# Start-up of the adaLN and attention block: first layer norm, transposed activations, first weight splits and load order spread over more engines and PSUM banks

A Trainium2 kernel in raw Bass, reviewed for correctness before it was run.

## The reference

~~~python
import numpy as np
import jax
import jax.numpy as jnp
def _softmax(x, axis=-1):
    return jax.nn.softmax(x, axis=axis)
def _gelu(x):
    return jax.nn.gelu(x, approximate=True)
def _silu(x):
    return jax.nn.silu(x)
def _sigmoid(x):
    return jax.nn.sigmoid(x)
def _layernorm(x, axis=-1, eps=1e-05):
    m = jnp.mean(x, axis=axis, keepdims=True)
    v = jnp.var(x, axis=axis, keepdims=True)
    return (x - m) / jnp.sqrt(v + eps)
def _scatter_add(tgt, idx, src, axis=0):
    return tgt.at[idx].add(src)
def _segment_sum(src, seg, n):
    return jax.ops.segment_sum(src, seg, n)
kernel_name = 'mk_adaln_d1_jaxref_r8_4e1b55'
def setup_inputs(seed: int=0):
    np.random.seed(seed)
    _w = jnp.asarray
    def _L0_attn_setup():
        import jax, jax.numpy as jnp
        import numpy as np
        H, KV, HD, HID = (32, 8, 128, 512)
        THETA, FACTOR, HI_FF, LO_FF, ORIG_MAX = (500000.0, 8.0, 4.0, 1.0, 1024)
        def _llama3_inv_freq():
            inv = 1.0 / THETA ** (np.arange(0, HD, 2, dtype=np.float64) / HD)
            wavelen = 2.0 * np.pi / inv
            low_wl = ORIG_MAX / LO_FF
            high_wl = ORIG_MAX / HI_FF
            smooth = (ORIG_MAX / wavelen - LO_FF) / (HI_FF - LO_FF)
            scaled = np.where(wavelen > low_wl, inv / FACTOR, inv)
            mid = (wavelen <= low_wl) & (wavelen >= high_wl)
            scaled = np.where(mid, (1 - smooth) * inv / FACTOR + smooth * inv, scaled)
            return scaled.astype(np.float32)
        def _rope_cos_sin(T):
            inv = _llama3_inv_freq()
            pos = np.arange(T, dtype=np.float32)
            freqs = pos[:, None] * inv[None, :]
            emb = np.concatenate([freqs, freqs], axis=-1)
            return (jnp.asarray(np.cos(emb)), jnp.asarray(np.sin(emb)))
        def _rotate_half(x):
            x1, x2 = jnp.split(x, 2, axis=-1)
            return jnp.concatenate([-x2, x1], axis=-1)
        key = jax.random.key(seed)
        ks = jax.random.split(key, 5)
        s = 1.0 / np.sqrt(HID)
        return {'x': jax.random.normal(ks[0], (1, 256, HID), jnp.float32), 'wq': jax.random.normal(ks[1], (HID, H * HD), jnp.float32) * s, 'wk': jax.random.normal(ks[2], (HID, KV * HD), jnp.float32) * s, 'wv': jax.random.normal(ks[3], (HID, KV * HD), jnp.float32) * s, 'wo': jax.random.normal(ks[4], (H * HD, HID), jnp.float32) * s}
    _L0_attn_in = _L0_attn_setup()
    def _L0_ffn_setup():
        import jax, jax.numpy as jnp
        import numpy as np
        RANKS = (8, 16, 32, 64)
        TOPK = 1
        SCALING = 1.0 / 4
        key = jax.random.key(seed)
        ks = jax.random.split(key, 7)
        D_IN, D_OUT, MAX_R, N_RANKS = (512, 512, 64, len(RANKS))
        B_, S_ = (4, 256)
        return {'hidden_states': jax.random.normal(ks[0], (B_, S_, D_IN), jnp.float32), 'W': jax.random.normal(ks[1], (D_OUT, D_IN), jnp.float32) * 0.02, 'b': jax.random.normal(ks[2], (D_OUT,), jnp.float32) * 0.02, 'A': jax.random.normal(ks[3], (MAX_R, D_IN), jnp.float32) * 0.02, 'B': jnp.zeros((D_OUT, MAX_R), jnp.float32) + jax.random.normal(ks[4], (D_OUT, MAX_R), jnp.float32) * 0.02, 'gate_w': jax.random.normal(ks[5], (N_RANKS, D_IN), jnp.float32) * 0.02, 'gate_b': jax.random.normal(ks[6], (N_RANKS,), jnp.float32) * 0.02}
    _L0_ffn_in = _L0_ffn_setup()
    _L0_c = _w((lambda *s: np.random.randn(*s).astype(np.float32) * 0.05)(1, 512))
    _L0_wmod = _w((lambda *s: np.random.randn(*s).astype(np.float32) * 0.05)(512, 6 * 512) * 512 ** (-0.5))
    _d = {'L0_attn_x': _L0_attn_in['x'], 'L0_attn_wq': _L0_attn_in['wq'], 'L0_attn_wk': _L0_attn_in['wk'], 'L0_attn_wv': _L0_attn_in['wv'], 'L0_attn_wo': _L0_attn_in['wo'], 'L0_ffn_W': _L0_ffn_in['W'], 'L0_ffn_b': _L0_ffn_in['b'], 'L0_ffn_A': _L0_ffn_in['A'], 'L0_ffn_B': _L0_ffn_in['B'], 'L0_ffn_gate_w': _L0_ffn_in['gate_w'], 'L0_ffn_gate_b': _L0_ffn_in['gate_b'], 'L0_c': _L0_c, 'L0_wmod': _L0_wmod}
    _x0 = _d['L0_attn_x']
    _d['L0_attn_x'] = jax.random.normal(jax.random.fold_in(jax.random.key(seed), 1), (1, 1024, 512), dtype=_x0.dtype)
    del _x0
    return _d
def reference(L0_attn_x, L0_attn_wq, L0_attn_wk, L0_attn_wv, L0_attn_wo, L0_ffn_W, L0_ffn_b, L0_ffn_A, L0_ffn_B, L0_ffn_gate_w, L0_ffn_gate_b, L0_c, L0_wmod):
    def _L0_attn_ref(x, wq, wk, wv, wo):
        import jax, jax.numpy as jnp
        import numpy as np
        H, KV, HD, HID = (32, 8, 128, 512)
        THETA, FACTOR, HI_FF, LO_FF, ORIG_MAX = (500000.0, 8.0, 4.0, 1.0, 1024)
        def _llama3_inv_freq():
            inv = 1.0 / THETA ** (np.arange(0, HD, 2, dtype=np.float64) / HD)
            wavelen = 2.0 * np.pi / inv
            low_wl = ORIG_MAX / LO_FF
            high_wl = ORIG_MAX / HI_FF
            smooth = (ORIG_MAX / wavelen - LO_FF) / (HI_FF - LO_FF)
            scaled = np.where(wavelen > low_wl, inv / FACTOR, inv)
            mid = (wavelen <= low_wl) & (wavelen >= high_wl)
            scaled = np.where(mid, (1 - smooth) * inv / FACTOR + smooth * inv, scaled)
            return scaled.astype(np.float32)
        def _rope_cos_sin(T):
            inv = _llama3_inv_freq()
            pos = np.arange(T, dtype=np.float32)
            freqs = pos[:, None] * inv[None, :]
            emb = np.concatenate([freqs, freqs], axis=-1)
            return (jnp.asarray(np.cos(emb)), jnp.asarray(np.sin(emb)))
        def _rotate_half(x):
            x1, x2 = jnp.split(x, 2, axis=-1)
            return jnp.concatenate([-x2, x1], axis=-1)
        B, T, _ = x.shape
        q = (x @ wq).reshape(B, T, H, HD).transpose(0, 2, 1, 3)
        k = (x @ wk).reshape(B, T, KV, HD).transpose(0, 2, 1, 3)
        v = (x @ wv).reshape(B, T, KV, HD).transpose(0, 2, 1, 3)
        cos, sin = _rope_cos_sin(T)
        q = q * cos + _rotate_half(q) * sin
        k = k * cos + _rotate_half(k) * sin
        rep = H // KV
        k = jnp.repeat(k, rep, axis=1)
        v = jnp.repeat(v, rep, axis=1)
        scores = jnp.einsum('bhtd,bhsd->bhts', q, k) * (1.0 / np.sqrt(HD))
        mask = jnp.tril(jnp.ones((T, T), dtype=bool))
        scores = jnp.where(mask, scores, -jnp.inf)
        att = jax.nn.softmax(scores, axis=-1)
        out = jnp.einsum('bhts,bhsd->bhtd', att, v)
        out = out.transpose(0, 2, 1, 3).reshape(B, T, H * HD)
        return out @ wo
    def _L0_ffn_ref(hidden_states, W, b, A, B, gate_w, gate_b):
        import jax, jax.numpy as jnp
        import numpy as np
        RANKS = (8, 16, 32, 64)
        TOPK = 1
        SCALING = 1.0 / 4
        bsz, seq, d_in = hidden_states.shape
        out = jnp.einsum('bsd,od->bso', hidden_states, W) + b
        x = hidden_states.reshape(-1, d_in)
        scores = x @ gate_w.T + gate_b
        probs = jax.nn.softmax(scores, axis=-1)
        routing_weights, selected = jax.lax.top_k(probs, TOPK)
        routing_weights = routing_weights / jnp.sum(routing_weights, axis=-1, keepdims=True)
        lora_outputs = jnp.stack([x @ A[:r, :].T @ B[:, :r].T for r in RANKS], axis=1)
        sel = jnp.take_along_axis(lora_outputs, selected[:, :, None], axis=1)
        final = jnp.sum(sel * routing_weights[:, :, None], axis=1)
        return out + final.reshape(bsz, seq, -1)
    x = L0_attn_x
    mod = (_silu(L0_c) @ L0_wmod).reshape(L0_c.shape[0], 6, 1, -1)
    sa, ca, ga, sb, cb, gb = (mod[:, 0], mod[:, 1], mod[:, 2], mod[:, 3], mod[:, 4], mod[:, 5])
    ga = (2 * (ga >= 0) - 1) * jnp.maximum(jnp.abs(ga), 0.25)
    gb = (2 * (gb >= 0) - 1) * jnp.maximum(jnp.abs(gb), 0.25)
    h = _layernorm(x, axis=-1) * (1 + ca) + sa
    x = x + ga * _L0_attn_ref(h, L0_attn_wq, L0_attn_wk, L0_attn_wv, L0_attn_wo)
    h = _layernorm(x, axis=-1) * (1 + cb) + sb
    x = x + gb * _L0_ffn_ref(h, L0_ffn_W, L0_ffn_b, L0_ffn_A, L0_ffn_B, L0_ffn_gate_w, L0_ffn_gate_b)
    return x
_drawn_inputs = setup_inputs
def setup_inputs(seed=0):
    import zlib
    import numpy as np
    out = dict(_drawn_inputs(seed))
    spreads = {}
    factors = {'L0_ffn_b': 8.0,
     'L0_ffn_A': 4.572,
     'L0_ffn_B': 4.578,
     'L0_ffn_gate_w': 7.443,
     'L0_ffn_gate_b': 8.0}
    for name, (base, spread) in spreads.items():
        noise = np.random.default_rng([zlib.crc32(name.encode()), seed]).standard_normal(out[name].shape)
        drawn = base * np.exp(spread * noise) if base else spread * noise
        out[name] = jnp.asarray(drawn.astype(out[name].dtype))
    for name, factor in factors.items():
        out[name] = (out[name] * factor).astype(out[name].dtype)
    return out
~~~

## The kernel before

This version passed the check below.

Parts that the change does not touch are left out, as marked.

~~~python
from contextlib import ExitStack
import numpy as np
import concourse.bass as bass
from concourse import mybir
from concourse.alu_op_type import AluOpType as ALU
ACT = mybir.ActivationFunctionType
AX_X = mybir.AxisListType.X
F32 = mybir.dt.float32
F32R = mybir.dt.float32r
P = 128
T = 1024
NT = T // P
D = 512
KC = D // P
HEADS, KV_HEADS, HD = 32, 8, 128
GROUPS = KV_HEADS
R = HEADS // KV_HEADS
HALF = 512
SCALE = 1.0 / float(np.sqrt(HD))
EPS = 1e-5
MASKED = -3.0e38
RANKS = (8, 16, 32, 64)
NR = len(RANKS)
MAX_R = RANKS[-1]
AG = MAX_R + NR
# ... lines 26 to 43 left out
def rank_columns():
    return np.tile(np.concatenate([RANKS, np.arange(MAX_R), [-0.5]]).astype(np.float32), (P, 1))
# ... lines 46 to 166 left out
ROW_START = (0, 4, 7, 9)
TURNS = ((0, (0,)), (1, (0, 1)), (2, (0, 1)), (2, (2,)), (3, (0, 1)), (3, (2, 3)))
def head_number(h, at, ahead=0):
    return R * (at.g + ahead) + h
LAST = R * GROUPS - 1
# ... lines 172 to 195 left out
def adaln_block(nc, x, wq, wk, wv, wo, ffn_w, ffn_b, ffn_a, ffn_bb, gate_w, gate_b, c, wmod, out):
    N = Numbers()
# ... lines 198 to 201 left out
    v_rows = nc.dram_tensor("v_rows", (4, P, 2 * P), F32).ap()
    p_rows = nc.dram_tensor("p_rows", (P, 10 * P), F32).ap()
    with ExitStack() as ctx:
        sb = lambda name, shape, dt=F32: ctx.enter_context(nc.sbuf_tensor(name, shape, dt))
        sem = lambda name: ctx.enter_context(nc.semaphore(name))
# ... lines 207 to 237 left out
        S = ctx.enter_context(nc.psum_tensor("scores", [P, 4, HALF], F32))
        TB = ctx.enter_context(nc.psum_tensor("transposed", [P, 2, HALF], F32))
        ACC = ctx.enter_context(nc.psum_tensor("accumulators", [P, 2, HALF], F32))
# ... lines 241 to 277 left out
        PIECES = {0: [256], 1: [256], 2: [384], 3: [512], 4: [384, 256], 5: [512, 256], 6: [512, 384], 7: [512, 512]}
        SCORES_BEFORE = {0: (1, 6), 1: (1, 6), 2: (1, 7), 3: (1, 7), 4: (0, 1), 5: (0, 3), 6: (0, 4), 7: (0, 5)}
        def pt_of(i, part, hi):
            js = parts(i)[part]
            n = len(js)
# ... lines 283 to 286 left out
            return buf[:, at:at + 3 * (n - 1) + 1:3, :]
        def pt_row(j, half, hi):
            if half == 0:
                buf = pa_hi if hi else pa_lo
# ... lines 291 to 310 left out
        def row_bank(j):
            return TB[:, N.slot("t", ("e", j), G7), 0:(4 - j) * P].rearrange("p (l a r) -> p l a r", a=4, r=32)
        def x_tile(t):
            return (qc, qr)[t // 2][:, t % 2, :] if t < 4 else p_large[:, (t - 4) // 2, (t % 2) * D:(t % 2 + 1) * D]
        def f32(ap):
# ... lines 316 to 318 left out
        W_FIRST = [("k", 0), ("q", 0), ("v", 0)]
        W_GROUP = [("q", 1), ("q", 2), ("wo", 0), ("q", 3), ("wo", 1), ("wo", 2)]
        W_LATE = [("q", 0), ("k", 0), ("v", 0), ("wo", 3)]
        W_PER = len(W_GROUP) + len(W_LATE)
        def w_number(what, at, ahead=0):
            if what in W_GROUP:
                base = len(W_FIRST) + W_GROUP.index(what) + 1 + W_PER * (at.g + ahead)
# ... lines 326 to 331 left out
            return base if at.turn is None else base + at.turn * W_PER
        def w_slot(what, at, ahead=0):
            return (w_number(what, Group(at.g), ahead) - 1) % 2
        def stage_count(what, at, ahead=0):
            n = w_number(what, Group(at.g), ahead)
            value = 16 * ((n + 1) // 2)
# ... lines 338 to 344 left out
        tm_hi = lambda s: h_hi[0:MAX_R, 3, D + P * s:D + P * (s + 1)]
        tm_lo = lambda s: h_lo[0:MAX_R, 3, D + P * s:D + P * (s + 1)]
        fw_in = trig[:].rearrange("p a (b n) -> p (a b) n", b=2)
        ag_in = turned[0:AG, 0:D]
        fb_in = turned[:, D:D + KC * MAX_R].rearrange("p (k n) -> p k n", k=KC)
        ag_t = vt[:, 0:KC * AG].rearrange("p (k n) -> p k n", k=KC)
        tm = lambda s: vt[:, 512 + MAX_R * s:512 + MAX_R * (s + 1)]
        tm_f = lambda s: vt[:, 768 + MAX_R * s:768 + MAX_R * (s + 1)]
        xn2 = lambda s: p_small[:, D * s:D * (s + 1)]
        h2_f = lambda s: trig[:, s, 0:D]
        f_tmp = lambda s: trig[:, s, D:T]
        ffn_bias = qc[:, 0, :]
        G7 = Group(GROUPS - 1)
        block = ctx.enter_context(nc.Block())
        @block.sync
        def _(sp):
            x_v = x[0].rearrange("(t p) d -> t p d", p=P)
            wmod_v = wmod.rearrange("(k p) n -> p k n", p=P)
            sp.dma_start(silu[:, 0, :], c.rearrange("o (k p) -> p (o k)", p=P), allow_slow_non_contiguous=True).then_inc(c_in, 16)
            sp.dma_start(ranks[:], ranks_c).then_inc(ranks_in, 16)
            sp.dma_start(ident[:], ident_c).then_inc(ident_in, 16)
            for t in range(NT):
                if t < KC:
                    sp.dma_start(mod_w[:, t, :], wmod_v[:, t, 0:2 * D]).then_inc(mod_in[t], 16)
                sp.dma_start(x_tile(t), x_v[t]).then_inc(x_in[t], 16)
            weights = {"q": (wq, R), "k": (wk, 1), "v": (wv, 1)}
            def load(what, at, ahead=0):
                kind, r = what
                s = w_slot(what, at, ahead)
                need(sp, w_lo, back_of(w_number(what, at, ahead), 2))
                if kind == "wo":
                    src = wo[bass.ds(((at.index + ahead) * R + r) * HD, HD), :]
                    dst = stage[:, s, :]
                else:
                    w, per = weights[kind]
                    src = w.rearrange("(k p) n -> p k n", p=P)[:, :, bass.ds(((at.index + ahead) * per + r) * HD, HD)]
                    dst = stage[:, s, :].rearrange("p (k n) -> p k n", k=KC)
                sp.dma_start(dst, src).then_inc(stage_in[s], 16)
            def turn_columns(n):
                sp.wait_ge(p_turned, turn_count(n, 3))
                if n:
                    sp.wait_ge(columns_in, 64 * n)
                sp.dma_start(p_rows, turned[:]).then_inc(rows_out, 16)
                sp.wait_ge(rows_out, 16 * (n + 1))
                if n:
                    sp.wait_ge(a_full, N.of[("a", ("pva", (n - 1) % R), (n - 1) // R)])
                src = p_rows.rearrange("(a c) (b m) -> b c a m", a=4, b=4)
                for b in range(4):
                    sp.dma_start(f32(pa_blocks(pa_lo)[32 * b:32 * b + 32]), src[b]).then_inc(columns_in, 16)
            def turn_value_rows(at):
                sp.wait_ge(a_taken, N.value("a", ("v", 1), at))
                if at.g:
                    sp.wait_ge(v_in, 64 * at.g)
                rows = vt[:].rearrange("p (b m) -> p b m", b=4)
                for a in range(4):
                    sp.dma_start(v_rows[a].rearrange("(b c) m -> c b m", b=4), rows[32 * a:32 * a + 32]).then_inc(v_out, 16)
                sp.wait_ge(v_out, 64 * (at.g + 1))
                if at.g:
                    sp.wait_ge(a_full, N.value("a", ("pvb", R - 1), at, -1))
                for a in range(4):
                    sp.dma_start(f32(v_lo[:, :, 32 * a:32 * a + 32]),
                                 v_rows[a].rearrange("p (j r) -> p j r", r=32)).then_inc(v_in, 16)
            g0 = Group(0)
            load(("k", 0), g0)
            load(("q", 0), g0)
            sp.dma_start(trig[:], trig_c).then_inc(tab_in, 16)
            load(("v", 0), g0)
            sp.dma_start(turned[:, 0:T], mask_c).then_inc(mask_in, 16)
            sp.wait_ge(a_full, N.value("a", ("mod", "ca"), g0))
            sp.dma_start(mod_w, wmod_v[:, :, 3 * D:5 * D]).then_inc(mod_in[0], 16)
            load(("q", 1), g0)
            turn_value_rows(g0)
            turn_columns(0)
            sp.wait_ge(a_full, N.value("a", ("mod", "sb"), g0))
            sp.dma_start(mod_w[:, :, 0:D], wmod_v[:, :, 2 * D:3 * D]).then_inc(mod_in[1], 16)
            sp.wait_ge(a_full, N.value("a", ("mod", "cb"), g0))
            sp.dma_start(mod_w[:, :, D:2 * D], wmod_v[:, :, 5 * D:6 * D]).then_inc(mod_in[2], 16)
            load(("q", 2), g0)
            load(("wo", 0), g0)
            sp.wait_ge(a_full, N.value("a", ("mod", "gb"), g0))
            sp.dma_start(y[:], x[0].rearrange("(t p) d -> p t d", p=P)).then_inc(y_in, 16)
            for g in range(GROUPS):
# ... lines 427 to 443 left out
                else:
                    load(("wo", 3), at)
                    sp.wait_ge(r_sum, N.value("r", ("q", (3, 1)), G7))
                    sp.wait_ge(a_taken, N.value("a", ("q", (3, 1)), G7))
                    sp.dma_start(fw_in, ffn_w.rearrange("(o p) i -> p o i", p=P)).then_inc(f_in, 16)
                if g + 1 < GROUPS:
# ... lines 450 to 461 left out
        def _(pe):
            def scores(h, i, at):
                back, tile = SCORES_BEFORE[i]
                hb, ahead = (h, 0) if not back else before(h, at)
# ... lines 466 to 504 left out
                else:
                    first, second = (N.value("t", (h, 7, part), at, ahead) for part in range(2))
                    steps = [(t_hi, first, hi_lo[:2], range(4)), (t_lo, first, hi_lo[2:], range(4)),
                             (t_lo, second, hi_lo, range(4, 8))]
                for done, count, products, keys in steps:
                    pe.wait_ge(done, count)
                    for v, hi in products:
                        for j in keys:
                            c0, pt = pt_row(j, half, hi)
                            mm = nc.tensor.matmul(acc[:, c0:HALF], v[:, j, :], pt, start=(hi and v is v_hi and j == 0),
                                                  stop=(not hi and j == 4 * half + 3))
                mm.then_inc(a_full, 1)
            def project(name, at, ahead=0):
                kind, which = name
                head, half = which if kind == "q" else (0, which)
                bank_free(name, at, ahead)
                pe.wait_ge(w_lo, w_number((kind, head), at, ahead))
                w, w_rest = {"q": (wq_hi, wq_lo), "k": (wk_hi, wk_lo), "v": (wv_hi, wv_lo)}[kind]
                acc = ACC[:, N.slot("a", name, at, ahead), :]
                n = 0
                for a, b in ((w, h_hi), (w, h_lo), (w_rest, h_hi)):
                    for k in range(KC):
                        mm = nc.tensor.matmul(acc, a[:, k, :], b[:, k, half * HALF:(half + 1) * HALF],
                                              start=(n == 0), stop=(n == 3 * KC - 1))
                        n += 1
                mm.then_inc(a_full, 1)
            def project_out(t, at, ahead):
                name = ("wo", t)
                need(pe, a_taken, N.last("a", at, (name, ahead, 2), ((("pva", "pvb")[t // 4], R - 1), ahead, 0)))
                pe.wait_ge(w_lo, w_number(("wo", R - 1), at, ahead))
                acc = ACC[:, N.slot("a", name, at, ahead), :]
                n = 0
                for a, b in ((o_hi, wo_hi), (o_hi, wo_lo), (o_lo, wo_hi)):
                    for r in range(R):
# ... lines 539 to 541 left out
                mm.then_inc(a_full, 1)
            def modulation(m, at):
                name = ("mod", m)
                bank_free(name, at, 0)
                acc = ACC[:, N.slot("a", name, at), :]
                if m in ("first", "second"):
                    pe.wait_ge(a_taken, N.value("a", ("mod", "ca" if m == "first" else "cb"), at))
                    for n in range(2 * KC):
                        mm = nc.tensor.matmul(acc[:, n:n + 1], vt[0:1, n * P:(n + 1) * P], ident[0:1, 0:1],
# ... lines 551 to 561 left out
                mm.then_inc(a_full, 1)
            def fill(h, place, at):
                for what, which, ahead in fillers(h, place, at.first):
                    if what == "wo":
# ... lines 566 to 570 left out
            def front(h, at):
                hb, ahead = before(h, at)
                scores(h, 0, at)
                scores(h, 1, at)
                fill(h, 1, at)
                scores(h, 2, at)
                if h or not at.first:
                    transposes(hb, 7, at, ahead)
                scores(h, 3, at)
                if h or not at.first:
                    weighted(hb, 1, at, ahead)
            def back(h, at):
                scores(h, 4, at)
                fill(h, 2, at)
                scores(h, 5, at)
                fill(h, 3, at)
                fill(h, 4, at)
                transposes(h, 4, at)
                scores(h, 6, at)
                transposes(h, 5, at)
                scores(h, 7, at)
                fill(h, 5, at)
                transposes(h, 6, at)
                weighted(h, 0, at)
            g0 = Group(0)
            pe.wait_ge(silu_done, 1)
            for k in range(KC):
                pe.wait_ge(mod_in[k], 16)
                for n, m in enumerate(("sa", "ca")):
                    mm = nc.tensor.matmul(ACC[0:1, N.slot("a", ("mod", m), g0), :], silu[:, 3, k:k + 1],
                                          mod_w[:, k, n * D:(n + 1) * D], start=(k == 0), stop=(k == KC - 1))
                    if k == KC - 1:
                        mm.then_inc(a_full, 1)
            pe.wait_ge(ident_in, 16)
            for half in range(2):
                for k in range(KC):
                    if k == 0:
                        pe.wait_ge(xn_done, 4 * (half + 1))
                    if half:
                        pe.wait_ge(h_done, k + 1)
                    for t in range(4):
                        mm = nc.tensor.transpose(S[:, k, t * P:(t + 1) * P],
                                                 x_tile(4 * half + t)[:, k * P:(k + 1) * P], ident[:])
                    mm.then_inc(xt_full, 1)
                    if half == 0 and k == 1:
                        modulation("first", g0)
            pe.wait_ge(h_done, KC)
            project(("k", 0), g0)
            project(("q", (0, 0)), g0)
            pe.wait_ge(h_done, 2 * KC)
            project(("q", (0, 1)), g0)
            project(("k", 1), g0)
            project(("v", 0), g0)
            project(("v", 1), g0)
            for h in range(R - 1):
                front(h, g0)
                back(h, g0)
            front(R - 1, g0)
            for g in range(1, GROUPS):
                at = Group(g)
                back(R - 1, Group(g - 1))
                for h in range(R - 1):
                    front(h, at)
# ... lines 634 to 694 left out
            def kept_ranks(t):
                pe.wait_ge(f_tm, t + 1)
                nc.tensor.transpose(TB[0:MAX_R, t % 2, 2 * P:3 * P], tm(t % 2), ident[:]).then_inc(f_tmt, 1)
            def dense(t):
                s = t % 2
# ... lines 700 to 731 left out
        def _(act):
# ... lines 733 to 736 left out
            def transposed_hi(h, i, at, ahead=0):
                for part, js in enumerate(parts(i)):
                    name = (h, i, part)
                    need(act, t_full, N.value("t", name, at, ahead))
                    src = TB[:, N.slot("t", name, at, ahead), 0:len(js) * P].rearrange("p (a b) -> p a b", b=P)
                    nc.scalar.activation(pt_of(i, part, True), src, ACT.Copy).then_inc(t_hi, 1)
            def early_hi(h, at):
                n = head_number(h, at)
                act.wait_ge(columns_in, 64 * (n + 1))
                nc.scalar.activation(pa_blocks(pa_hi), f32(pa_blocks(pa_lo)), ACT.Copy).then_inc(pa_hi_done, 1)
            def value_hi(at):
                act.wait_ge(v_in, 64 * (at.g + 1))
                nc.scalar.activation(v_hi[:], f32(v_lo[:]), ACT.Copy).then_inc(v_hi_done, 1)
            def output_hi(h, half, at, ahead=0):
                name = (("pva", "pvb")[half], h)
                need(act, a_full, N.value("a", name, at, ahead))
                nc.scalar.activation(o_hi[:, h, half * HALF:(half + 1) * HALF],
                                     ACC[:, N.slot("a", name, at, ahead), :], ACT.Copy).then_inc(a_hi, 1)
            def swap_halves(name, at, ahead=0):
                need(act, a_full, N.value("a", name, at, ahead))
# ... lines 757 to 759 left out
                nc.scalar.activation(dst[0:HD // 2, :], acc[HD // 2:HD, :], ACT.Copy)
                nc.scalar.activation(dst[HD // 2:HD, :], acc[0:HD // 2, :], ACT.Copy).then_inc(a_swapped, 1)
            def rotated_hi(name, at, ahead=0):
                kind, which = name
# ... lines 764 to 767 left out
                nc.scalar.activation(dst[:, half * HALF:(half + 1) * HALF], qc[:, N.slot("r", name, at, ahead), :],
                                     ACT.Copy).then_inc(r_hi, 1)
            def split_hi(what, at, ahead=0):
                kind, r = what
                s = w_slot(what, at, ahead)
# ... lines 773 to 775 left out
                else:
                    act.wait_ge(stage_in[s], stage_count(what, at, ahead))
                if kind == "wo":
                    last_use = (("wo", NT - 1), ahead - 1)
# ... lines 780 to 783 left out
                dst = wo_hi[:, r, :] if kind == "wo" else dst[:].rearrange("p k n -> p (k n)")
                nc.scalar.activation(dst, stage[:, s, :], ACT.Copy).then_inc(w_hi, 1)
            def fill(h, place, at, jobs=slice(None)):
                for what, which, ahead in fillers(h, place, at.first)[jobs]:
                    if what in "qk":
# ... lines 789 to 833 left out
                exp(h, 7, at)
                if last:
                    fill(h, 5, at, slice(0, 1))
                if h in (0, 3):
                    early_hi(h, at)
                fill(h, 5, at, slice(1 if last else 0, None))
                if last:
                    rotated_hi(("k", 0), at, 1)
                transposed_hi(h, 6, at)
                if last:
                    split_hi(("wo", 3), at)
            g0 = Group(0)
            act.wait_ge(c_in, 16)
            nc.scalar.activation(silu[:, 1, :], silu[:, 0, :], ACT.Exp, scale=-1.0).then_inc(silu_done_exp, 1)
            for t in range(NT):
                act.wait_ge(ln_stat, t + 1)
                nc.scalar.activation(x_tile(t), x_tile(t), ACT.Identity, bias=shift[:, t:t + 1],
                                     scale=rstd[:, t:t + 1]).then_inc(xn_done, 1)
                if t == 3:
                    for n, m in enumerate(("sa", "ca")):
                        number = N.value("a", ("mod", m), Group(0))
                        act.wait_ge(a_full, number)
                        nc.scalar.activation(vt[0:1, n * D:(n + 1) * D], ACC[0:1, N.slot("a", ("mod", m), Group(0)), :],
                                             ACT.Copy).then_inc(a_taken, 1)
            act.wait_ge(a_taken, N.value("a", ("mod", "first"), g0))
            def h_high(n):
                half, k = divmod(n, KC)
                act.wait_ge(h_f32, n + 1)
                nc.scalar.activation(h_hi[:, k, half * HALF:(half + 1) * HALF], S[:, k, :], ACT.Copy).then_inc(h_hi_done, 1)
            for n in range(2 * KC):
                k = n % KC
                act.wait_ge(xt_full, n + 1)
                nc.scalar.activation(S[:, k, :], S[:, k, :], ACT.Identity, bias=modc[:, 0, k:k + 1],
                                     scale=modc[:, 1, k:k + 1]).then_inc(h_f32, 1)
                if n >= 1:
                    h_high(n - 1)
                if n in (4, 5):
                    split_hi(W_FIRST[n - 4], g0)
            h_high(2 * KC - 1)
            swap_halves(("k", 0), g0)
            swap_halves(("q", (0, 0)), g0)
            rotated_hi(("k", 0), g0)
            split_hi(W_FIRST[2], g0)
            swap_halves(("q", (0, 1)), g0)
            rotated_hi(("q", (0, 0)), g0)
            swap_halves(("k", 1), g0)
            rotated_hi(("q", (0, 1)), g0)
            rotated_hi(("k", 1), g0)
            for h in range(R - 1):
                front(h, g0)
                back(h, g0)
            front(R - 1, g0)
            for g in range(1, GROUPS):
                at = Group(g)
                back(R - 1, Group(g - 1))
# ... lines 889 to 891 left out
                front(R - 1, at)
            def weight_hi(name, dst, rows=P, cols=D):
                act.wait_ge(a_full, N.value("a", name, G7))
                nc.scalar.activation(dst, ACC[0:rows, N.slot("a", name, G7), 0:cols], ACT.Copy).then_inc(f_whi, 1)
            def early_row_hi(j):
                act.wait_ge(t_full, N.value("t", ("e", j), G7))
                nc.scalar.activation(pa_row(pa_hi, j), row_bank(j), ACT.Copy).then_inc(t_hi, 1)
            early_row_hi(0)
            early_row_hi(1)
# ... lines 901 to 917 left out
            def second_norm(t):
# ... lines 919 to 923 left out
                nc.scalar.activation(xn2(t % 2), y[:, t, :], ACT.Identity, bias=shift[:, t:t + 1],
                                     scale=rstd[:, t:t + 1]).then_inc(f_xn, 1)
            def second_h(t):
                s = t % 2
# ... lines 928 to 935 left out
            def second_h_hi(t):
                s = t % 2
                act.wait_ge(f_aff, t + 1)
                if t >= 2:
                    act.wait_ge(f_ffn, t - 1)
                nc.scalar.activation(h2_hi(s).rearrange("p k n -> p (k n)"), h2_f(s), ACT.Copy).then_inc(f_hi, 1)
            def router_exp(t):
                s = t % 2
# ... lines 944 to 952 left out
            for t in range(NT + 1):
# ... lines 954 to 957 left out
                if t >= 1:
                    s = (t - 1) % 2
                    act.wait_ge(f_tmt, t)
                    nc.scalar.activation(tm_hi(s), TB[0:MAX_R, s, 2 * P:3 * P], ACT.Copy).then_inc(f_tmhi, 1)
                if t + 1 < NT:
                    second_h_hi(t + 1)
# ... lines 964 to 966 left out
        def _(dve):
            linked = [0]
            def link(ins):
                linked[0] += 1
                ins.then_inc(vec, 1)
                dve.wait_ge(vec, linked[0])
            def masked(h, i, at):
# ... lines 974 to 983 left out
                nc.vector.tensor_tensor_reduce(row(i), S_flat[:, c0:c0 + n], mask[:, T - n:T], -SCALE, 3.4e38,
                                               ALU.add, ALU.min, negmax[:, i:i + 1]).then_inc(s_masked, 1)
            def inverse(h, i, at):
                need(dve, s_exp, N.value("s", (h, i), at))
                nc.vector.reciprocal(rowinv[:, i:i + 1], rowsum[:, i:i + 1]).then_inc(s_inv, 1)
            def transposed_lo(h, i, at, ahead=0):
                for part, js in enumerate(parts(i)):
# ... lines 991 to 993 left out
                    nc.vector.tensor_tensor(pt_of(i, part, False), src, f32(pt_of(i, part, True)),
                                            ALU.subtract).then_inc(t_lo, 1)
            def turn(h, at, *tiles):
                n = head_number(h, at)
                if n == LAST:
                    return
                for i, js in TURNS:
                    if i in tiles:
# ... lines 1002 to 1004 left out
                        src = row(i)[:, js[0] * P:(js[-1] + 1) * P].rearrange("p (j b c) -> p j b c", b=4, c=32)
                        nc.vector.transpose(turned_blocks(i, js), src).then_inc(p_turned, 1)
            def early_lo(h, at):
                n = head_number(h, at)
# ... lines 1009 to 1051 left out
            def split_lo(what, at, ahead=0):
                kind, r = what
                s = w_slot(what, at, ahead)
                dve.wait_ge(w_hi, w_number(what, at, ahead))
                hi, lo = {"q": (wq_hi, wq_lo), "k": (wk_hi, wk_lo), "v": (wv_hi, wv_lo), "wo": (wo_hi, wo_lo)}[kind]
                if kind == "wo":
                    hi, lo = hi[:, r, :], lo[:, r, :]
                else:
                    hi, lo = hi[:].rearrange("p k n -> p (k n)"), lo[:].rearrange("p k n -> p (k n)")
                nc.vector.tensor_tensor(lo, stage[:, s, :], f32(hi), ALU.subtract).then_inc(w_lo, 1)
            def take_modulation(m, at):
                name = ("mod", m)
                dve.wait_ge(a_full, N.value("a", name, at))
                acc = ACC[:, N.slot("a", name, at), :]
                if m in ("sb", "cb"):
                    dve.wait_ge(v_out, 64)
                    c0 = 0 if m == "sb" else D
                    nc.vector.tensor_copy(vt[0:1, c0:c0 + D], acc[0:1, :]).then_inc(a_taken, 1)
                elif m in ("first", "second"):
                    r = 0 if m == "first" else 2
                    nc.vector.tensor_copy(modc[:, r, :], acc[:, 0:KC])
                    nc.vector.tensor_scalar(modc[:, r + 1, :], acc[:, KC:2 * KC], 1.0, None, ALU.add).then_inc(a_taken, 1)
                else:
                    gate = ga_b if m == "ga" else gb_b
# ... lines 1076 to 1079 left out
                    nc.vector.scalar_tensor_tensor(out=gate[:], in0=gate[:], scalar=-1.0, in1=acc, op0=ALU.add,
                                                   op1=ALU.mult).then_inc(a_taken, 1)
            def fill(h, place, at, jobs=slice(None), back=0):
                for what, which, ahead in fillers(h, place, at.g == back)[jobs]:
                    ahead -= back
# ... lines 1085 to 1172 left out
            def norm(x_t, t, done):
                link(nc.vector.bn_stats(stats[:, t, :], x_t))
                link(nc.vector.bn_aggr(mv[:, t, :], stats[:, t, :]))
                nc.vector.tensor_scalar(rstd[:, t:t + 1], mv[:, t, 1:2], EPS, None, ALU.add).then_inc(done, 1)
            dve.wait_ge(silu_done_exp, 1)
            link(nc.vector.tensor_scalar(silu[:, 1, :], silu[:, 1, :], 1.0, None, ALU.add))
            link(nc.vector.reciprocal(silu[:, 2, :], silu[:, 1, :]))
            nc.vector.tensor_tensor(silu[:, 3, :], silu[:, 0, :], silu[:, 2, :], ALU.mult).then_inc(silu_done, 1)
            for t in range(NT):
                dve.wait_ge(x_in[t], 16)
                norm(x_tile(t), t, ln_var)
            g0 = Group(0)
            take_modulation("first", g0)
            for n in range(2 * KC):
                half, k = divmod(n, KC)
                cols = slice(half * HALF, (half + 1) * HALF)
                dve.wait_ge(h_hi_done, n + 1)
                nc.vector.tensor_tensor(h_lo[:, k, cols], S[:, k, :],
                                        f32(h_hi[:, k, cols]), ALU.subtract).then_inc(h_done, 1)
                if n in (3, 4):
                    split_lo(W_FIRST[n - 3], g0)
            dve.wait_ge(tab_in, 16)
            times_cos(("k", 0), g0)
            times_cos(("q", (0, 0)), g0)
            rotated_lo(("k", 0), g0)
            split_lo(W_FIRST[2], g0)
            times_cos(("q", (0, 1)), g0)
            rotated_lo(("q", (0, 0)), g0)
            times_cos(("k", 1), g0)
            rotated_lo(("q", (0, 1)), g0)
            rotated_lo(("k", 1), g0)
            copy_values(0, g0)
            copy_values(1, g0)
            dve.wait_ge(mask_done, 1)
            for h in range(R - 1):
                front(h, g0)
                back(h, g0)
            front(R - 1, g0)
            for g in range(1, GROUPS):
# ... lines 1212 to 1216 left out
                front(R - 1, at)
            def weight_lo(name, number, hi=None, lo=None, rows=P):
                dve.wait_ge(f_whi, number)
                if hi is None:
                    nc.vector.engine_nop().then_inc(a_taken, 1)
                else:
                    nc.vector.tensor_tensor(lo, ACC[0:rows, N.slot("a", name, G7), :], f32(hi), ALU.subtract).then_inc(a_taken, 1)
            def early_row_lo(j):
                dve.wait_ge(t_hi, N.value("t", ("e", j), G7))
                nc.vector.tensor_tensor(pa_row(pa_lo, j), row_bank(j), f32(pa_row(pa_hi, j)), ALU.subtract).then_inc(t_lo, 1)
            early_row_lo(0)
            early_row_lo(1)
# ... lines 1229 to 1250 left out
            def second_norm(t):
                dve.wait_ge(a_taken, N.value("a", ("wo", t), G7))
                norm(y[:, t, :], t, f_var)
            second_norm(0)
# ... lines 1255 to 1257 left out
            def second_h_lo(t):
                s = t % 2
                dve.wait_ge(f_hi, t + 1)
                nc.vector.tensor_tensor(h2_lo(s).rearrange("p k n -> p (k n)"), h2_f(s),
                                        f32(h2_hi(s).rearrange("p k n -> p (k n)")), ALU.subtract).then_inc(f_lo, 1)
            def router_logits(t):
                s = t % 2
# ... lines 1265 to 1269 left out
            def route(t):
# ... lines 1271 to 1282 left out
                nc.vector.scalar_tensor_tensor(out=tm(s), in0=ranks[:, NR:NR + MAX_R], scalar=rank, in1=tm_f(s), op0=ALU.is_lt,
                                               op1=ALU.mult).then_inc(f_tm, 1)
            def kept_ranks_lo(t):
                s = t % 2
                dve.wait_ge(f_tmhi, t + 1)
                nc.vector.tensor_tensor(tm_lo(s), TB[0:MAX_R, s, 2 * P:3 * P], f32(tm_hi(s)), ALU.subtract).then_inc(f_tmlo, 1)
            def gated(t):
                dve.wait_ge(f_full, t + 1)
                if t >= 2:
                    dve.wait_ge(f_out, t - 1)
                nc.vector.tensor_tensor(f_tmp(t % 2), S[:, t % 2, :], gb_b[:], ALU.mult).then_inc(f_gated, 1)
            second_h_lo(0)
            output_lo(3, 1, G7)
# ... lines 1296 to 1312 left out
        def _(pool):
            def normalise(h, i, at):
                need_apart(pool, pool_passed, (s_inv, N.value("s", (h, i), at)))
                nc.gpsimd.tensor_scalar(row(i), row(i), rowinv[:, i:i + 1], 1.0, ALU.mult, ALU.mult).then_inc(s_norm, 1)
            def rotate(name, at, ahead=0):
                kind, which = name
# ... lines 1319 to 1322 left out
                nc.gpsimd.tensor_tensor(qr[:, s, :], qr[:, s, :], trig[:, 1, half * HALF:(half + 1) * HALF],
                                        ALU.mult).then_inc(r_sin, 1)
                need(pool, r_sin, n)
                need(pool, a_taken, N.value("a", name, at, ahead))
                nc.gpsimd.tensor_tensor(qc[:, s, :], qc[:, s, :], qr[:, s, :], ALU.add).then_inc(r_sum, 1)
            def scale_wo(r, at):
                s = w_slot(("wo", r), at)
                pool.wait_ge(stage_in[s], stage_count(("wo", r), at))
                nc.gpsimd.tensor_tensor(stage[:, s, :], stage[:, s, :], ga_b[:], ALU.mult).then_inc(wo_scaled, 1)
            def front(h, at):
                if h or not at.first:
# ... lines 1334 to 1356 left out
            g0 = Group(0)
            roots = [0]
            def root_and_shift(t, var, done):
                pool.wait_ge(var, t + 1)
                nc.gpsimd.tensor_tensor(rstd[:, t:t + 1], rstd[:, t:t + 1], ranks[:, NR + MAX_R:], ALU.pow).then_inc(root, 1)
                roots[0] += 1
                pool.wait_ge(root, roots[0])
                nc.gpsimd.tensor_scalar(shift[:, t:t + 1], mv[:, t, 0:1], rstd[:, t:t + 1], -1.0, ALU.mult,
                                        ALU.mult).then_inc(done, 1)
            pool.wait_ge(ranks_in, 16)
            for t in range(NT):
                root_and_shift(t, ln_var, ln_stat)
            pool.wait_ge(tab_in, 16)
            rotate(("k", 0), g0)
            rotate(("q", (0, 0)), g0)
            rotate(("q", (0, 1)), g0)
            pool.wait_ge(mask_in, 16)
            nc.gpsimd.tensor_copy(mask[:], turned[:, 0:T]).then_inc(mask_done, 1)
            rotate(("k", 1), g0)
            for h in range(R - 1):
                front(h, g0)
                if h == 1:
                    pool.wait_ge(a_taken, N.value("a", ("mod", "ga"), g0))
                back(h, g0)
            front(R - 1, g0)
            for g in range(1, GROUPS):
                at = Group(g)
                back(R - 1, Group(g - 1))
                for h in range(R - 1):
                    front(h, at)
# ... lines 1387 to 1393 left out
            root_and_shift(1, f_var, f_stat)
            pool.wait_ge(b_in, 32)
            nc.gpsimd.tensor_tensor(ffn_bias, ffn_bias, gb_b[:], ALU.mult).then_inc(f_bias, 1)
            pool.wait_ge(f_bias, 1)
            def add_bias(t):
                pool.wait_ge(f_xn, t + 1)
                nc.gpsimd.tensor_tensor(y[:, t, :], y[:, t, :], ffn_bias, ALU.add).then_inc(f_y, 1)
            add_bias(0)
            for t in range(NT + 1):
# ... lines 1403 to 1406 left out
                if t >= 1:
                    pool.wait_ge(f_y, t)
                    pool.wait_ge(f_gated, t)
                    nc.gpsimd.tensor_tensor(y[:, t - 1, :], y[:, t - 1, :], f_tmp((t - 1) % 2), ALU.add).then_inc(f_out, 1)
    return nc
_INS = ["L0_attn_x", "L0_attn_wq", "L0_attn_wk", "L0_attn_wv", "L0_attn_wo", "L0_ffn_W", "L0_ffn_b", "L0_ffn_A",
        "L0_ffn_B", "L0_ffn_gate_w", "L0_ffn_gate_b", "L0_c", "L0_wmod"]
_OUTS = [((1, T, D), "float32")]
def kernel(**inputs):
# ... lines 1416 to 1421 left out
    for name in _INS:
        a = _np.ascontiguousarray(inputs[name])
        arrays[f"in_{name}_dram"] = a
        args.append(nc.dram_tensor(f"in_{name}_dram", a.shape, _mybir.dt.from_np(a.dtype), kind="ExternalInput").ap())
    for i, (shape, dtype) in enumerate(_OUTS):
        dt = _mybir.dt.from_np(_np.dtype(dtype))
        args.append(nc.dram_tensor(f"out_{i}_dram", shape, dt, kind="ExternalOutput").ap())
# ... lines 1429 to 1433 left out
~~~

## The change

The change shortens the serial start of the kernel. The eight transposed activation blocks are spread over six PSUM banks (`SPREAD`), and their affine step is shared between ACT and DVE. The hi/lo splits of the first key and query weights move to Pool, and DVE normalises the last x tile. Three small loads move to the ACT queue, the mask load and its copy come earlier, and the first projections begin on `h_hi` before `h_lo` is complete. PE also runs one filler ahead of `scores(0, 4)` while it would otherwise wait.

~~~diff
--- before.py
+++ after.py
@@ -353,17 +353,17 @@
         xn2 = lambda s: p_small[:, D * s:D * (s + 1)]
         h2_f = lambda s: trig[:, s, 0:D]
         f_tmp = lambda s: trig[:, s, D:T]
         ffn_bias = qc[:, 0, :]
+        SPREAD = [(0, k, S[:, k, :]) for k in range(KC)]
+        SPREAD += [(1, 2, TB[:, 0, :]), (1, 3, TB[:, 1, :]), (1, 0, S[:, 0, :]), (1, 1, S[:, 1, :])]
+        BY_DVE, BY_ACT = (0, 1, 4, 5), (2, 3, 6, 7)
         G7 = Group(GROUPS - 1)
         block = ctx.enter_context(nc.Block())
         @block.sync
         def _(sp):
             x_v = x[0].rearrange("(t p) d -> t p d", p=P)
             wmod_v = wmod.rearrange("(k p) n -> p k n", p=P)
-            sp.dma_start(silu[:, 0, :], c.rearrange("o (k p) -> p (o k)", p=P), allow_slow_non_contiguous=True).then_inc(c_in, 16)
-            sp.dma_start(ranks[:], ranks_c).then_inc(ranks_in, 16)
-            sp.dma_start(ident[:], ident_c).then_inc(ident_in, 16)
             for t in range(NT):
                 if t < KC:
                     sp.dma_start(mod_w[:, t, :], wmod_v[:, t, 0:2 * D]).then_inc(mod_in[t], 16)
                 sp.dma_start(x_tile(t), x_v[t]).then_inc(x_in[t], 16)
@@ -407,10 +407,10 @@
             g0 = Group(0)
             load(("k", 0), g0)
             load(("q", 0), g0)
             sp.dma_start(trig[:], trig_c).then_inc(tab_in, 16)
+            sp.dma_start(turned[:, 0:T], mask_c).then_inc(mask_in, 16)
             load(("v", 0), g0)
-            sp.dma_start(turned[:, 0:T], mask_c).then_inc(mask_in, 16)
             sp.wait_ge(a_full, N.value("a", ("mod", "ca"), g0))
             sp.dma_start(mod_w, wmod_v[:, :, 3 * D:5 * D]).then_inc(mod_in[0], 16)
             load(("q", 1), g0)
             turn_value_rows(g0)
@@ -513,17 +513,21 @@
                             c0, pt = pt_row(j, half, hi)
                             mm = nc.tensor.matmul(acc[:, c0:HALF], v[:, j, :], pt, start=(hi and v is v_hi and j == 0),
                                                   stop=(not hi and j == 4 * half + 3))
                 mm.then_inc(a_full, 1)
-            def project(name, at, ahead=0):
+            def project(name, at, ahead=0, fresh=0):
                 kind, which = name
                 head, half = which if kind == "q" else (0, which)
                 bank_free(name, at, ahead)
                 pe.wait_ge(w_lo, w_number((kind, head), at, ahead))
+                if fresh:
+                    pe.wait_ge(h_hi_done, fresh)
                 w, w_rest = {"q": (wq_hi, wq_lo), "k": (wk_hi, wk_lo), "v": (wv_hi, wv_lo)}[kind]
                 acc = ACC[:, N.slot("a", name, at, ahead), :]
                 n = 0
                 for a, b in ((w, h_hi), (w, h_lo), (w_rest, h_hi)):
+                    if fresh and n == KC:
+                        pe.wait_ge(h_done, fresh)
                     for k in range(KC):
                         mm = nc.tensor.matmul(acc, a[:, k, :], b[:, k, half * HALF:(half + 1) * HALF],
                                               start=(n == 0), stop=(n == 3 * KC - 1))
                         n += 1
@@ -579,10 +583,14 @@
                 scores(h, 3, at)
                 if h or not at.first:
                     weighted(hb, 1, at, ahead)
             def back(h, at):
-                scores(h, 4, at)
-                fill(h, 2, at)
+                if at.first and h == 0:
+                    fill(h, 2, at)
+                    scores(h, 4, at)
+                else:
+                    scores(h, 4, at)
+                    fill(h, 2, at)
                 scores(h, 5, at)
                 fill(h, 3, at)
                 fill(h, 4, at)
                 transposes(h, 4, at)
@@ -601,25 +609,22 @@
                                           mod_w[:, k, n * D:(n + 1) * D], start=(k == 0), stop=(k == KC - 1))
                     if k == KC - 1:
                         mm.then_inc(a_full, 1)
             pe.wait_ge(ident_in, 16)
-            for half in range(2):
-                for k in range(KC):
-                    if k == 0:
-                        pe.wait_ge(xn_done, 4 * (half + 1))
-                    if half:
-                        pe.wait_ge(h_done, k + 1)
-                    for t in range(4):
-                        mm = nc.tensor.transpose(S[:, k, t * P:(t + 1) * P],
-                                                 x_tile(4 * half + t)[:, k * P:(k + 1) * P], ident[:])
-                    mm.then_inc(xt_full, 1)
-                    if half == 0 and k == 1:
-                        modulation("first", g0)
-            pe.wait_ge(h_done, KC)
-            project(("k", 0), g0)
+            for n, (half, k, bank) in enumerate(SPREAD):
+                if n % KC == 0:
+                    pe.wait_ge(xn_done, 4 * (half + 1))
+                if half and k < 2:
+                    pe.wait_ge(h_done, k + 1)
+                for t in range(4):
+                    mm = nc.tensor.transpose(bank[:, t * P:(t + 1) * P],
+                                             x_tile(4 * half + t)[:, k * P:(k + 1) * P], ident[:])
+                mm.then_inc(xt_full, 1)
+                if n == 1:
+                    modulation("first", g0)
+            project(("k", 0), g0, fresh=KC)
             project(("q", (0, 0)), g0)
-            pe.wait_ge(h_done, 2 * KC)
-            project(("q", (0, 1)), g0)
+            project(("q", (0, 1)), g0, fresh=2 * KC)
             project(("k", 1), g0)
             project(("v", 0), g0)
             project(("v", 1), g0)
             for h in range(R - 1):
@@ -842,11 +847,14 @@
                 transposed_hi(h, 6, at)
                 if last:
                     split_hi(("wo", 3), at)
             g0 = Group(0)
+            act.dma_start(silu[:, 0, :], c.rearrange("o (k p) -> p (o k)", p=P), allow_slow_non_contiguous=True).then_inc(c_in, 16)
+            act.dma_start(ranks[:], ranks_c).then_inc(ranks_in, 16)
+            act.dma_start(ident[:], ident_c).then_inc(ident_in, 16)
             act.wait_ge(c_in, 16)
             nc.scalar.activation(silu[:, 1, :], silu[:, 0, :], ACT.Exp, scale=-1.0).then_inc(silu_done_exp, 1)
-            for t in range(NT):
+            for t in range(NT - 1):
                 act.wait_ge(ln_stat, t + 1)
                 nc.scalar.activation(x_tile(t), x_tile(t), ACT.Identity, bias=shift[:, t:t + 1],
                                      scale=rstd[:, t:t + 1]).then_inc(xn_done, 1)
                 if t == 3:
@@ -856,25 +864,33 @@
                         nc.scalar.activation(vt[0:1, n * D:(n + 1) * D], ACC[0:1, N.slot("a", ("mod", m), Group(0)), :],
                                              ACT.Copy).then_inc(a_taken, 1)
             act.wait_ge(a_taken, N.value("a", ("mod", "first"), g0))
             def h_high(n):
-                half, k = divmod(n, KC)
-                act.wait_ge(h_f32, n + 1)
-                nc.scalar.activation(h_hi[:, k, half * HALF:(half + 1) * HALF], S[:, k, :], ACT.Copy).then_inc(h_hi_done, 1)
-            for n in range(2 * KC):
-                k = n % KC
+                half, k, bank = SPREAD[n]
                 act.wait_ge(xt_full, n + 1)
-                nc.scalar.activation(S[:, k, :], S[:, k, :], ACT.Identity, bias=modc[:, 0, k:k + 1],
+                dst = h_hi[:, k, half * HALF:(half + 1) * HALF]
+                if n in BY_DVE:
+                    nc.scalar.activation(dst, bank, ACT.Identity, bias=modc[:, 0, k:k + 1],
+                                         scale=modc[:, 1, k:k + 1]).then_inc(h_hi_done, 1)
+                else:
+                    act.wait_ge(h_f32, BY_ACT.index(n) + 1)
+                    nc.scalar.activation(dst, bank, ACT.Copy).then_inc(h_hi_done, 1)
+            def h_affine(n):
+                half, k, bank = SPREAD[n]
+                act.wait_ge(xt_full, n + 1)
+                nc.scalar.activation(bank, bank, ACT.Identity, bias=modc[:, 0, k:k + 1],
                                      scale=modc[:, 1, k:k + 1]).then_inc(h_f32, 1)
-                if n >= 1:
-                    h_high(n - 1)
-                if n in (4, 5):
-                    split_hi(W_FIRST[n - 4], g0)
-            h_high(2 * KC - 1)
+            for half in range(2):
+                h_high(4 * half)
+                h_high(4 * half + 1)
+                h_affine(4 * half + 2)
+                h_affine(4 * half + 3)
+                h_high(4 * half + 2)
+                h_high(4 * half + 3)
             swap_halves(("k", 0), g0)
+            split_hi(W_FIRST[2], g0)
             swap_halves(("q", (0, 0)), g0)
             rotated_hi(("k", 0), g0)
-            split_hi(W_FIRST[2], g0)
             swap_halves(("q", (0, 1)), g0)
             rotated_hi(("q", (0, 0)), g0)
             swap_halves(("k", 1), g0)
             rotated_hi(("q", (0, 1)), g0)
@@ -1182,21 +1198,24 @@
                 dve.wait_ge(x_in[t], 16)
                 norm(x_tile(t), t, ln_var)
             g0 = Group(0)
             take_modulation("first", g0)
-            for n in range(2 * KC):
-                half, k = divmod(n, KC)
+            dve.wait_ge(ln_stat, NT)
+            nc.vector.tensor_scalar(x_tile(NT - 1), x_tile(NT - 1), rstd[:, NT - 1:NT], shift[:, NT - 1:NT], ALU.mult,
+                                    ALU.add).then_inc(xn_done, 1)
+            dve.wait_ge(a_taken, N.value("a", ("mod", "first"), g0))
+            for n, (half, k, bank) in enumerate(SPREAD):
                 cols = slice(half * HALF, (half + 1) * HALF)
                 dve.wait_ge(h_hi_done, n + 1)
-                nc.vector.tensor_tensor(h_lo[:, k, cols], S[:, k, :],
-                                        f32(h_hi[:, k, cols]), ALU.subtract).then_inc(h_done, 1)
-                if n in (3, 4):
-                    split_lo(W_FIRST[n - 3], g0)
+                if n in BY_DVE:
+                    link(nc.vector.tensor_scalar(bank, bank, modc[:, 1, k:k + 1], modc[:, 0, k:k + 1], ALU.mult, ALU.add))
+                nc.vector.tensor_tensor(h_lo[:, k, cols], bank, f32(h_hi[:, k, cols]), ALU.subtract).then_inc(h_done, 1)
             dve.wait_ge(tab_in, 16)
             times_cos(("k", 0), g0)
+            dve.wait_ge(w_lo, 2)
+            split_lo(W_FIRST[2], g0)
             times_cos(("q", (0, 0)), g0)
             rotated_lo(("k", 0), g0)
-            split_lo(W_FIRST[2], g0)
             times_cos(("q", (0, 1)), g0)
             rotated_lo(("q", (0, 0)), g0)
             times_cos(("k", 1), g0)
             rotated_lo(("q", (0, 1)), g0)
@@ -1365,14 +1384,25 @@
                                         ALU.mult).then_inc(done, 1)
             pool.wait_ge(ranks_in, 16)
             for t in range(NT):
                 root_and_shift(t, ln_var, ln_stat)
+            def split_first(what):
+                n = w_number(what, g0)
+                pool.wait_ge(stage_in[w_slot(what, g0)], stage_count(what, g0))
+                hi, lo = {"q": (wq_hi, wq_lo), "k": (wk_hi, wk_lo)}[what[0]]
+                hi, lo = hi[:].rearrange("p k n -> p (k n)"), lo[:].rearrange("p k n -> p (k n)")
+                src = stage[:, w_slot(what, g0), :]
+                nc.gpsimd.tensor_copy(hi, src).then_inc(w_hi, 1)
+                pool.wait_ge(w_hi, n)
+                nc.gpsimd.tensor_tensor(lo, src, f32(hi), ALU.subtract).then_inc(w_lo, 1)
+            split_first(("k", 0))
+            split_first(("q", 0))
+            pool.wait_ge(mask_in, 16)
+            nc.gpsimd.tensor_copy(mask[:], turned[:, 0:T]).then_inc(mask_done, 1)
             pool.wait_ge(tab_in, 16)
             rotate(("k", 0), g0)
             rotate(("q", (0, 0)), g0)
             rotate(("q", (0, 1)), g0)
-            pool.wait_ge(mask_in, 16)
-            nc.gpsimd.tensor_copy(mask[:], turned[:, 0:T]).then_inc(mask_done, 1)
             rotate(("k", 1), g0)
             for h in range(R - 1):
                 front(h, g0)
                 if h == 1:
~~~

## The check

The check is the build for the chip, then a run in the instruction-level simulator with its race detector on. The run must end, and the outputs must be finite and agree with the reference within bounds. The ways it can end:

A. it passes
B. a data race: two accesses to the same memory (SBUF, PSUM or DRAM) that nothing orders, a PSUM bank conflict among them
C. a semaphore race: a wait that different increments can meet, or an increment or clear that is not ordered with a wait and can change what the wait sees
D. deadlock or hang: instructions wait on each other for ever, whether the build finds the cycle, the simulator stops, or the run times out
E. NaN or inf turns up in an output or on the way
F. wrong values: finite, but they differ from the reference by more than the check allows
G. a read of memory that was never written or still holds another tile's data, or an access out of bounds
H. the build refuses the kernel: no space, an operand or instruction that the hardware rules do not allow, or a check of the builder such as low-precision accumulation
I. the chip stops the program with an error

## The review, before the run

**PSUM banks in `SPREAD`.** n=0..3 use S0..S3, n=4,5 use TB0 and TB1, and n=6,7 reuse S0 and S1.
- The reuse is held by `if half and k < 2: pe.wait_ge(h_done, k + 1)`. That gives h_done≥1 for S0 and ≥2 for S1, the counts after DVE has finished n=0 and n=1. ACT's reads come earlier through `h_hi_done`.
- TB is next written by `transposes`. PE reaches those only after `project(("q", (0, 1)), g0, fresh=2 * KC)`, which waits for h_done≥8. Safe.

**Affine step.**
- For `BY_DVE` blocks, ACT only reads the bank. DVE waits for `h_hi_done` n+1, rewrites the bank under `link`, then subtracts.
- For `BY_ACT` blocks, h_f32 must reach 1, 2, 3, 4 for n=2, 3, 6, 7. ACT issues the affines in that order. Safe.
- ACT and DVE may round the affine differently. `h_lo` is taken against DVE's value, so hi+lo stays consistent.

**`fresh` projections.** h_hi_done and h_done rise in `SPREAD` order, so 4 covers half 0 and 8 covers half 1. The h_done wait stands before the first `h_lo` product (n == KC). Safe.

**`xn_done`.** ACT now adds seven and DVE adds one.
- DVE's increment follows `take_modulation("first")`, which needs PE's `modulation("first")`, issued after PE's wait for 4. It cannot stand in for one of ACT's first four.
- The wait for 8 needs all eight increments. Safe.

**`stage`.** k uses slot 0 at count 16, q slot 1 at 16, and v slot 0 at 32. Load v waits for w_lo≥1 and load q1 for w_lo≥2, so Pool's reads are finished before each overwrite.

**`w_lo`.** Pool adds 1 and 2, and DVE adds 3. The new `dve.wait_ge(w_lo, 2)` forces v's increment after q's, so PE's waits for 1, 2 and 3 each have one meaning.

**`w_hi`, the least trusted place.** It used to have one producer, ACT. Now Pool adds for k and q in `split_first`, and ACT adds for v in `split_hi(W_FIRST[2], g0)`. Pool itself waits with `pool.wait_ge(w_hi, n)`, so n=2 for q.

What must precede ACT's v increment:
- `swap_halves(("k", 0), g0)` needs a_full of k0, and that projection needs w_lo≥1.
- stage_in[0]≥32 needs load v, which also needs only w_lo≥1.
- Both follow Pool's k split. Neither follows Pool's `tensor_copy` of q.

So w_hi can reach 2 as {k, v} while q's copy is unfinished. Pool's `tensor_tensor` could then read an unfinished `wq_hi`.

The old place of this split, after `rotated_hi(("k", 0), g0)`, would have closed the gap. That call waits for a result of Pool's `rotate`, which comes after both `split_first` calls. The change moves the split ahead of it. DVE received an explicit wait for the same hazard on w_lo; ACT received none in the visible lines. The omitted lines of `split_hi` appear to concern last uses, of which the v split in group 0 has none.

In real timing q's copy probably wins. It starts right after k's subtract, while the v load still has to pay the roughly 2 µs fixed cost that the Trainium skill's page "DMA: Bandwidth & Descriptors" gives. That is a margin of time, not an order, and a detector that checks orderings need not see the bad interleaving.

DVE's wait for w_hi≥3 is sound, because w_lo≥2 already implies q's hi copy.

**Deadlock.** Trig and mask are issued before load v's wait, so Pool's mask copy and rotations can proceed. The one uncertain point is `fill(0, 2)` ahead of `scores(0, 4)`. It would need an ACC bank whose release follows tile 4, and the filler table is not shown.

**Build.** Pool now writes the hi and lo weights, with the same roles as the ACT and DVE versions. The ACT-issued loads are plain DMAs. Little risk.

**Mask and the last tile.** `turned` is next written by DVE's turns, after `mask_done`. `x*rstd + shift` has its operands in the right order, after `ln_stat` 8.

Chances: A 0.19, B 0.06, C 0.62, D 0.05, E 0.01, F 0.03, G 0.01, H 0.03, I 0.00.

Forecast: C

## The result

The version failed with a semaphore race.

~~~text
SemaphoreRace: Activation (I-7612) increments semaphore 156:w_hi from 2 to 3 and is not ordered after Pool (I-13631)'s wait for it >= 2, which can be met by Pool (I-13629) (incremented it to 2) and also by this update: on hardware the wait may pass after either.
~~~

## The repair

A later version passed the same check. Against the failing version:

~~~diff
--- before.py
+++ after.py
@@ -881,18 +881,19 @@
                                      scale=modc[:, 1, k:k + 1]).then_inc(h_f32, 1)
             for half in range(2):
                 h_high(4 * half)
                 h_high(4 * half + 1)
                 h_affine(4 * half + 2)
                 h_affine(4 * half + 3)
                 h_high(4 * half + 2)
                 h_high(4 * half + 3)
             swap_halves(("k", 0), g0)
+            act.wait_ge(w_lo, 2)
             split_hi(W_FIRST[2], g0)
             swap_halves(("q", (0, 0)), g0)
             rotated_hi(("k", 0), g0)
             swap_halves(("q", (0, 1)), g0)
             rotated_hi(("q", (0, 0)), g0)
             swap_halves(("k", 1), g0)
             rotated_hi(("q", (0, 1)), g0)
             rotated_hi(("k", 1), g0)
             for h in range(R - 1):
@@ -1205,19 +1206,18 @@
             dve.wait_ge(a_taken, N.value("a", ("mod", "first"), g0))
             for n, (half, k, bank) in enumerate(SPREAD):
                 cols = slice(half * HALF, (half + 1) * HALF)
                 dve.wait_ge(h_hi_done, n + 1)
                 if n in BY_DVE:
                     link(nc.vector.tensor_scalar(bank, bank, modc[:, 1, k:k + 1], modc[:, 0, k:k + 1], ALU.mult, ALU.add))
                 nc.vector.tensor_tensor(h_lo[:, k, cols], bank, f32(h_hi[:, k, cols]), ALU.subtract).then_inc(h_done, 1)
             dve.wait_ge(tab_in, 16)
             times_cos(("k", 0), g0)
-            dve.wait_ge(w_lo, 2)
             split_lo(W_FIRST[2], g0)
             times_cos(("q", (0, 0)), g0)
             rotated_lo(("k", 0), g0)
             times_cos(("q", (0, 1)), g0)
             rotated_lo(("q", (0, 0)), g0)
             times_cos(("k", 1), g0)
             rotated_lo(("q", (0, 1)), g0)
             rotated_lo(("k", 1), g0)
             copy_values(0, g0)
~~~

## Which parts matter

Each of these was run through the same check:

- only the part of the repair at lines 890 to 890 (from `split_hi(W_FIRST[2], g0)`) of the failing version: passed the check
- only the part of the repair at lines 1214 to 1214 (from `dve.wait_ge(w_lo, 2)`) of the failing version: failed with a semaphore race, as before

## Why

The fault is in who raises `w_hi` and in what order. The old version split all of `W_FIRST` on ACT, so one engine raised the count in program order. The change gives the first two splits to Pool and leaves the third on ACT.

Pool's part is `split_first`. For k, `nc.gpsimd.tensor_copy(hi, src).then_inc(w_hi, 1)` makes the count 1, and `pool.wait_ge(w_hi, n)` waits with n=1. For q the same lines make the count 2 and wait with n=2. That second wait is meant to say that q's copy into `wq_hi` is complete, because the next instruction subtracts `f32(hi)`.

ACT's part is `split_hi(W_FIRST[2], g0)`, the value weights, which adds one more to `w_hi`. It now stands directly after `swap_halves(("k", 0), g0)`. Two waits can be traced before its increment:

- `swap_halves` waits for `a_full` of the first key projection. PE starts that projection after `pe.wait_ge(w_lo, w_number((kind, head), at, ahead))`, which is w_lo ≥ 1 for k. The projection that needs w_lo ≥ 2 comes later in PE's order.
- The value weights are number 3, so they use slot (3−1) % 2 = 0 and the stage count 16·((3+1)//2) = 32. Their load has to wait only for the earlier user of slot 0, which is k.

Both chains lead back to Pool's k split, and neither to Pool's wait for 2. ACT's increment may therefore come while Pool is still before that wait. The count can reach 2 as k + q or as k + v.

The tool's message has this form. By the count, Pool I-13629 is q's copy, I-13631 has the wait for ≥ 2, and Activation I-7612 is the value split. In the simulated run ACT raised the count from 2 to 3, so the harmless order was the one that occurred. The checker objected because nothing forces it.

The repair adds `act.wait_ge(w_lo, 2)` before ACT's split. The second increment of `w_lo` sits on Pool's q subtract, which follows the wait on `w_hi` in Pool's order. ACT's increment is thus ordered after the wait, and only k + q can meet it. This is a cure: it adds the missing edge. With only this line added, the check passed.

The other part removes `dve.wait_ge(w_lo, 2)` from DVE. Alone, it failed with a semaphore race as before, so that line was not the cause. It had guarded the third increment of `w_lo`, made by DVE. Once ACT waits for w_lo ≥ 2, DVE's wait for w_hi ≥ 3 inside `split_lo` already implies the same order, so the line is redundant. The full repair passed without it.

The rest of the change (`SPREAD`, the shared affine, `fresh`, the earlier loads, the `back` swap) is kept unchanged in the repaired version, which passed. Moving the value split back behind `rotated_hi(("k", 0), g0)` might also supply the order, through Pool's `rotate`, which follows both splits. The wait inside `rotated_hi` is in lines left out, and that repair was not run.

The evidence does not settle how large the time margin is between q's copy and the value split.

## On a chip

A semaphore on the chip counts in the same way, so by the code Pool's wait could pass on ACT's increment, for example if q's weight load lands late and the value split goes first. Whether `wq_lo` would then be wrong is not shown: the Trainium skill's page "GPSIMD Engine Reference" has each core finish its own share of one instruction before the next, and copy and subtract cover the same partitions, but it does not say that a core's own writes have landed by then. No chip run is shown.

## The review in hindsight

The forecast was right, and so was the cause. The deciding step was to list every producer of `w_hi` after the change and ask "What must precede ACT's v increment". It traced `swap_halves` and the value load back to w_lo ≥ 1 only, and concluded that "w_hi can reach 2 as {k, v}". It also saw that DVE had received a wait for the matching hazard on `w_lo` and ACT none, and the wait that cured the fault is that same one on ACT.

One gap lies in the timing remark that q's copy "starts right after k's subtract". In `split_first` that copy first waits on `stage_in` for q's own slot. A late q load could let the value split go first, a condition that the remark, though hedged with "probably", left out. The forecast did not rest on it.

## What to carry to other kernels

When a change hands some producers of a counting semaphore to another engine, list all its increments and, for each wait, check that later increments by other engines are ordered after that wait or after all the increments that it counts. If a wait on the shared semaphore still relies on an order that came free from one engine's program order, that order has to be supplied again, by an explicit wait or by a chain of waits that can be traced in the code. Here a wait for the consumer's own completion count, placed before the other engine's increment, was enough for the check to pass. A run in which the increments happen to fall in the right order does not clear the race.
